# A change to a kernel

A Trainium2 kernel in raw Bass. Each change is traced through the code before it is run; then its result is given, and at the end why.

## The inputs

From the reference program:

~~~python
kernel_name = 'mk_conv_seq_d4_conv_nhwc128_d1afa3'
~~~

The reference program's inputs, by name, type and shape:

~~~text
x: float32 [4, 64, 64, 128]
L0_conv_qkv_w: float32 [128, 384]
L0_conv_qkv_b: float32 [384]
L0_conv_proj_w: float32 [128, 128]
L0_conv_proj_b: float32 [128]
L0_conv_rpb: float32 [4, 13, 13]
L0_conv_g1_w: float32 [128, 64]
L0_conv_g1_b: float32 [64]
L0_conv_g2_w: float32 [64, 1]
L0_conv_g2_b: float32 [1]
L1_conv_gn_scale: float32 [128]
L1_conv_gn_bias: float32 [128]
L1_conv_wq: float32 [128, 128]
L1_conv_bq: float32 [128]
L1_conv_wk: float32 [128, 128]
L1_conv_bk: float32 [128]
L1_conv_wv: float32 [128, 128]
L1_conv_bv: float32 [128]
L1_conv_wo: float32 [128, 128]
L1_conv_bo: float32 [128]
L2_conv_W_left: float32 [128, 128]
L2_conv_b_left: float32 [128]
L2_conv_W_right: float32 [128, 128]
L2_conv_b_right: float32 [128]
L2_conv_W_gate: float32 [128, 128]
L2_conv_b_gate: float32 [128]
L2_conv_W_eq: float32 [128, 128]
L2_conv_b_eq: float32 [128]
L2_conv_W_out: float32 [128, 128]
L2_conv_b_out: float32 [128]
L2_conv_ln_scale: float32 [128]
L2_conv_ln_bias: float32 [128]
L3_conv_Win: float32 [128, 512]
L3_conv_conv_w: float32 [256, 1, 3, 3]
L3_conv_conv_b: float32 [256]
L3_conv_Wxproj: float32 [256, 10]
L3_conv_dt_weight: float32 [4, 256, 8]
L3_conv_A_log: float32 [1024, 1]
L3_conv_D_param: float32 [1024]
L3_conv_dt_bias: float32 [1024]
L3_conv_gamma: float32 [256]
L3_conv_beta: float32 [256]
L3_conv_Wout: float32 [256, 128]
~~~

## The kernel

This version passes the check below. Parts that the changes do not touch are left out, as marked.

~~~python
from contextlib import ExitStack
import numpy as np
import concourse.bass as bass
from concourse import mybir
F32 = mybir.dt.float32
F32R = mybir.dt.float32r
ALU = mybir.AluOpType
ACT = mybir.ActivationFunctionType
AX = mybir.AxisListType
NI = 4
HW = 64
TOK = HW * HW
C = 128
def f32(t):
    return t.bitcast(F32)
class Stage:
    def __init__(self, nc, ctx, name):
        self.nc, self.ctx, self.name, self.sems = nc, ctx, name, []
    def sb(self, name, shape, dt=F32):
        return self.ctx.enter_context(self.nc.sbuf_tensor(f"{self.name}_{name}", shape, dt))
    def ps(self, name, shape, dt=F32):
        return self.ctx.enter_context(self.nc.psum_tensor(f"{self.name}_{name}", shape, dt))
    def sem(self, name):
        s = self.nc.alloc_semaphore(f"{self.name}_{name}")
        self.sems.append(s)
        return s
    def slots(self, name, n):
        return [self.sem(f"{name}{i}") for i in range(n)]
# ... lines 29 to 37 left out
class Waits:
    def __init__(self, e):
        self.e, self.seen = e, {}
    def wait_ge(self, sem, value):
        if self.seen.get(sem.num, 0) < value:
            self.seen[sem.num] = value
            self.e.wait_ge(sem, value)
def row(v, a, b):
    return v.rearrange("(a p) -> a p", a=1)[:, a:b].broadcast_to([128, b - a])
def col(v):
    return v.rearrange("(p a) -> p a", a=1)
def layer0(nc, io, vs, x1):
    with ExitStack() as ctx:
        P = Stage(nc, ctx, "l0")
        S32 = 32.0 ** -0.5
        NB = NI * 8
        N = NB * 4
        ident = P.sb("ident", [128, 128])
# ... lines 56 to 79 stand in the diff
        psO = P.ps("O", [128, 512])
        psF = P.ps("F", [128, 512])
# ... lines 82 to 95 stand in the diff
            G, i = (n + 1) // 4 + 2, (n + 1) % 4
            return [(("k", "q", "v", "hide")[i], G)] if G < NB else []
        def opening(n):
            return n // 4 + 1 if n % 4 == 0 and 2 <= n // 4 + 1 < NB else None
        early = {("q", 0): psS[:, 0, :], ("k", 0): psS[:, 1, :], ("k", 1): psS[:, 2, :], ("q", 1): psF[:], ("v", 1): psO[:]}
        before = [("q", 0), ("k", 0), ("k", 1), ("v", 0), ("q", 1), ("v", 1), ("hide", 0), ("open", 0), ("hide", 1), ("open", 1), ("k", 2)]
# ... lines 102 to 113 stand in the diff
            else:
                w.wait_ge(P_full, p_use[job] + 1)
        def emptied(w, job):
            if job in early:
                w.wait_ge(early_free, e_use[job] + 1)
            else:
                w.wait_ge(P_free, p_use[job] + 1)
        def where(n):
            G, i = divmod(n, 4)
            b, rb = divmod(G, 8)
            r0, c0 = 8 * rb, 16 * i
            return b, r0, c0, min(max(r0 - 3, 0), 50), min(max(c0 - 3, 0), 42)
        def near(G):
# ... lines 127 to 139 stand in the diff
                for x in what:
                    emptied(w, (x, G))
                if G >= 3:
                    w.wait_ge(S_full, 16 * (G - 3) + 16)
                halves = hl[:, G % 2].rearrange("p u j n -> p (u j) n")
                q_at, k_at = G % 3, 3 + G % 8
                to = slice(q_at if "q" in what else k_at, k_at + 1 if "k" in what else q_at + 1, k_at - q_at)
                for h in range(4):
                    hs = slice(32 * h, 32 * h + 32)
                    for k, (q_part, k_part) in enumerate(((0, 2), (1, 2), (0, 3))):
                        part = slice(q_part if "q" in what else k_part, k_part + 1 if "k" in what else q_part + 1, k_part - q_part)
                        e.dma_start(f32(kq[32 * k:32 * k + 32, h, to, :]), f32(halves[hs, part, :])).then_inc(landed or kq_in[G % 4], 16)
            def keep_v(G):
                b, rb = divmod(G, 8)
                emptied(w, ("v", G))
                e.dma_start(vs[b, 8 * rb:8 * rb + 8].rearrange("(t r) c d -> (r c) t d", r=2), vst[:, G % 2, :].rearrange("p (t c) -> p t c", t=4)).then_inc(v_out[G % 4], 16)
            def bring(n):
                b, r0, c0, kr, kc = where(n)
                for x in near(n // 4):
                    w.wait_ge(v_out[x % 4], 16 * (x // 4 + 1))
                if n >= 5:
                    w.wait_ge(attended, n - 4)
                for j, (o, m) in enumerate(((0, 5), (5, 5), (10, 4))):
# ... lines 163 to 181 stand in the diff
            for n in range(N + 6):
                if n + 1 < N:
                    bring(n + 1)
                if n == 1:
                    for k in range(3, 6):
                        bias(k)
                elif n in (14, 18, 22):
                    bias(6 + (n - 14) // 4)
                for what, G in jobs(n):
                    if what == "q":
# ... lines 192 to 206 stand in the diff
                if n >= 2:
# ... lines 208 to 215 stand in the diff
                    base(n - 2)
                if 0 <= n - 5 < N:
                    b, r0, c0, _, _ = where(n - 5)
                    w.wait_ge(y_done, n - 4)
                    e.dma_start(x1[b, r0:r0 + 8, c0:c0 + 16, :], ys[:, (n - 5) % 3, :]).then_inc(y_out[(n - 5) % 3], 16)
                if n + 1 < N:
                    bring(n + 1)
            for i in range(3):
                w.wait_ge(y_out[i], 16 * len(range(i, N, 3)))
# ... lines 225 to 258 stand in the diff
                G, i4, u = n // 4, n % 4, 4 * n + h
                if u >= 3:
                    w.wait_ge(scored, u - 2)
                else:
                    w.wait_ge(early_free, 3)
                for x in near(G):
                    w.wait_ge(kq_in[x % 4], 192 * (x // 4 + 1))
                if G == 1:
                    w.wait_ge(q1_in, 192)
                e.matmul(psS[:, u % 3, 0:308], kq[:, h, G % 3, 128 * i4:128 * i4 + 128], kimg[:, h, kr:kr + 14, kc:kc + 22],
                         start=True, stop=True).then_inc(S_full, 1)
            def turn(n, h):
                s, v = n % 3, 4 * n + h
                if v < 2:
                    w.wait_ge(prepared, 1)
# ... lines 274 to 284 stand in the diff
                t.then_inc(T_full, 1)
            def attend(n):
                w.wait_ge(T_odd, 2 * n + 2)
                w.wait_ge(T_even, 2 * n + 2)
                w.wait_ge(vg_in[n % 5], 48 * (n // 5 + 1))
                if n:
                    w.wait_ge(O_out, n)
                else:
                    w.wait_ge(early_free, 5)
                for j, m in enumerate((110, 110, 88)):
                    for h in range(4):
                        hs = slice(32 * h, 32 * h + 32)
                        t = e.matmul(psO[hs, 0:128], vg[0:m, n % 5, j, hs], ptb[0:m, n % 2, h, 128 * j:128 * j + 128],
# ... lines 298 to 304 stand in the diff
                for h in range(4):
                    if n < N:
                        score(n, h)
                    if 0 <= n - 2 < N:
                        turn(n - 2, h)
                    if h == 1 and 0 <= n - 4 < N:
                        w.wait_ge(normed, n - 3)
                        e.matmul(psF[:, 128:256], ot[:, n % 2, :], wp[:], start=True, stop=True).then_inc(Y_full, 1)
                if 0 <= n - 3 < N:
                    attend(n - 3)
# ... lines 315 to 324 stand in the diff
                if what in ("q", "k"):
                    t = 0 if what == "q" else 1
                    full(w, (what, G))
                    if G >= 2:
                        w.wait_ge(kq_in[(G - 2) % 4], 192 * ((G - 2) // 4 + 1))
# ... lines 330 to 342 stand in the diff
                if 0 <= n - 4 < N:
                    w.wait_ge(attended, n - 3)
                    if n >= 6:
                        w.wait_ge(Y_full, n - 5)
                    e.activation(ot[:, n % 2, :], psO[:, 0:128], ACT.Copy).then_inc(O_out, 1)
                for h in range(4):
                    if 0 <= n - 1 < N:
                        s, p = (n - 1) % 3, (n - 1) % 4
                        w.wait_ge(maxed, n)
                        e.activation(pr[:, s, h, :], pr[:, s, h, :], ACT.Exp, bias=st[:, p, 4 + h:5 + h], accum_out=st[:, p, 8 + h:9 + h]).then_inc(exped, 1)
                    if 0 <= n - 2 < N and h % 2 == 0:
                        w.wait_ge(T_full, 4 * (n - 2) + h + 1)
                        if n >= 4:
# ... lines 356 to 362 stand in the diff
                            project(what, G)
        def vector(e):
            w = Waits(e)
            def project(what, G):
                s, free = G % 2, early_free if (what, G) in early else P_free
                bank = early.get((what, G), psP[:])
                if what in ("q", "k"):
                    t = 0 if what == "q" else 1
                    w.wait_ge(hi_done, hi_use[what, G] + 1)
                    e.scalar_tensor_tensor(hl[:, s, t, 1, :], bank, cols[:, t:t + 1], f32(hl[:, s, t, 0, :]), ALU.add, ALU.subtract).then_inc(free, 1)
                elif what == "v":
                    full(w, (what, G))
                    w.wait_ge(weights, 128)
                    if G >= 2:
# ... lines 377 to 388 stand in the diff
            def score(n, h):
                b, r0, c0, kr, kc = where(n)
                cls = 3 * {0: 0, 3: 1, 6: 2}[r0 - kr] + {0: 0, 3: 1, 6: 2}[c0 - kc]
                s, u = n % 3, 4 * n + h
                w.wait_ge(S_full, u + 1)
                w.wait_ge(bias_in[cls], 16)
                if n >= 3:
                    w.wait_ge(T_full, 4 * (n - 3) + 4)
                if n >= 4:
                    w.wait_ge(summed, n - 3)
                e.tensor_tensor_reduce(pr[:, s, h, :], psS[:, u % 3, 0:308], bm[:, 4 * cls + h, :], 1.0, -3.0e38,
                                       ALU.add, ALU.max, st[:, n % 4, h:h + 1]).then_inc(scored, 1)
                if h == 3:
                    w.wait_ge(scored, u + 1)
# ... lines 403 to 411 stand in the diff
                e.tensor_tensor(ot[:, n % 2, :], psF[:, 0:128], ot[:, n % 2, :], ALU.mult).then_inc(normed, 1)
            def finish(n):
                w.wait_ge(Y_full, n + 1)
                w.wait_ge(based, n + 1)
# ... lines 416 to 422 stand in the diff
            e.tensor_scalar(wqkv[:, 0:128], wqkv[:, 0:128], S32, None, ALU.mult).then_inc(prepared, 1)
            for what, G in before[:4]:
                project(what, G)
            w.wait_ge(weights, 128)
            e.tensor_scalar(cols[:, 4:5], cols[:, 4:5], -1.0, None, ALU.mult).then_inc(prepared, 1)
            for what, G in before[4:]:
                project(what, G)
            for n in range(N + 6):
                if 0 <= n - 4 < N:
                    normalise(n - 4)
                for h in range(4):
                    if n < N:
                        score(n, h)
                    if 0 <= n - 2 < N and h % 2:
# ... lines 437 to 439 left out
                        e.tensor_copy(ptb[0:110, n % 2, h, :], psT[0:110, 1, 0:384]).then_inc(T_odd, 1)
                    if h == 1:
                        if 0 <= n - 4 < N:
                            finish(n - 4)
                        for what, G in jobs(n):
                            project(what, G)
                        if opening(n) is not None:
                            project("open", opening(n))
# ... lines 448 to 450 left out
def layer1(nc, io, x1, x1t, x2):
    with ExitStack() as ctx:
        P = Stage(nc, ctx, "l1")
        SC = float(C) ** -0.5
        STEPS = 256 * NI
        ident = P.sb("ident", [128, 128])
# ... lines 457 to 459 left out
        cols = P.sb("cols", [128, 8])
# ... lines 461 to 463 left out
        pr = P.sb("pr", [128, 5, TOK])
        qh, ql = P.sb("qh", [128, TOK], F32R), P.sb("ql", [128, TOK], F32R)
        kh, kl = P.sb("kh", [128, TOK], F32R), P.sb("kl", [128, TOK], F32R)
# ... lines 467 to 470 left out
        st = P.sb("st", [128, 5, 20])
# ... lines 472 to 474 left out
        xs = P.sb("xs", [128, 2, 128])
        ys = P.sb("ys", [128, 2, 128])
        psS = P.ps("S", [128, 3, 512])
        psT = P.ps("T", [128, 2, 512])
        psO = P.ps("O", [128, 2, 512])
        psF = P.ps("F", [128, 512])
        ident_in, x_first, weights, xc_in, xt_out = P.sem("ident_in"), P.slots("x_first", 4), P.sem("weights"), P.slots("xc_in", 2), P.slots("xt_out", 2)
        xs_in, y_out = P.slots("xs_in", 2), P.slots("y_out", 2)
        S_full, T_full, pv_done, F_full = P.sem("S_full"), P.sem("T_full"), P.sem("pv_done"), P.sem("F_full")
        S_free = P.slots("S_free", 3)
        split_hi, hi_done, exped, p_hi, o_out, rooted = (P.sem(x) for x in ("split_hi", "hi_done", "exped", "p_hi", "o_out", "rooted"))
        w_hi, w_lo, bob_done, stats, moments, affine = (P.sem(x) for x in ("w_hi", "w_lo", "bob_done", "stats", "moments", "affine"))
        maxed, p_lo, denom, y_done = (P.sem(x) for x in ("maxed", "p_lo", "denom", "y_done"))
        lo_done, biased = P.sem("lo_done"), P.sem("biased")
# ... lines 489 to 508 left out
        first = [("channels", 0, ch) for ch in range(8)] + [("moments", 0, k) for k in range(3)]
# ... lines 510 to 513 left out
        def bank(*use):
# ... lines 515 to 546 left out
        for job in first:
# ... lines 548 to 574 left out
        def xc_wait(w, *use):
# ... lines 576 to 583 left out
            else:
                w.wait_ge(stats, n + 1)
                xt_wait(w, *divmod(n, 8))
        def sync(e):
            w = Waits(e)
            e.dma_start(ident[:], io["ident"]).then_inc(ident_in, 16)
# ... lines 590 to 597 left out
            for step in steps:
                for job in at.get(step, ()):
                    what, b, *a = job
                    if what == "raw":
                        i = xc_use[job][0]
                        xc_wait(w, *job)
# ... lines 604 to 607 left out
                    elif what == "norm" and b:
                        i = xc_use[job][0]
                        xc_wait(w, *job)
                        xt_wait(w, b, a[0])
                        e.dma_start(xc[:, i], x1t[b, :, 512 * a[0]:512 * a[0] + 512]).then_inc(xc_in[i], 16)
                if 0 <= step < STEPS and step % 16 == 15:
                    G = step // 16
                    for q in range(2):
                        n = 2 * (G % 16) + q
                        if G:
                            w.wait_ge(y_done, 2 * G - 1 + q)
                        e.dma_start(xs[:, q, :], x1[G // 16, 2 * n:2 * n + 2].rearrange("r c d -> (r c) d")).then_inc(xs_in[q], 16)
                if step % 16 == 3 and step > 16:
                    G = step // 16 - 1
                    for q in range(2):
                        n = 2 * (G % 16) + q
                        w.wait_ge(y_done, 2 * G + q + 1)
                        e.dma_start(x2[G // 16, 2 * n:2 * n + 2].rearrange("r c d -> (r c) d"), ys[:, q, :]).then_inc(y_out[q], 16)
            for q in range(2):
                w.wait_ge(y_out[q], 16 * 16 * NI)
        def tensor(e):
# ... lines 629 to 674 left out
            w.wait_ge(weights, 176)
            e.matmul(psF[:, 0:128], cols[:, 4:5].broadcast_to([128, 128]), wraw[:, 3, :], start=True, stop=True).then_inc(F_full, 1)
            for k in (1, 2):
                fold(0, k)
            for step in steps:
# ... lines 680 to 721 left out
                if step % 16 == 3 and step > 16:
                    G = step // 16 - 1
                    w.wait_ge(o_out, G + 1)
                    if G:
                        w.wait_ge(y_done, 2 * G)
# ... lines 727 to 731 left out
        def scalar(e):
# ... lines 733 to 744 left out
            def normal(b, ch, kind):
# ... lines 746 to 753 left out
                e.activation(nh[:, z % 2, :], xc[:, i] if b else first_x[:, 512 * ch:512 * ch + 512], ACT.Identity, bias=g[:, 8:9], scale=g[:, 7:8]).then_inc(split_hi, 1)
            def product(b, ch, kind):
                sl = slice(512 * ch, 512 * ch + 512)
                if kind == 0:
                    for k, name, dh in ((1, "k", kh), (0, "q", qh)):
# ... lines 759 to 762 left out
                        e.activation(dh[:, sl], psS[:, bk, :], ACT.Identity, bias=cols[:, k:k + 1]).then_inc(hi_done, 1)
# ... lines 764 to 769 left out
            for dst, src in ((grp[:], io["group"]), (wraw[:, 0, :], io["L1_conv_wq"]), (wraw[:, 1, :], io["L1_conv_wk"]),
# ... lines 771 to 773 left out
                e.dma_start(dst, src, allow_slow_non_contiguous=True).then_inc(weights, 16)
# ... lines 775 to 806 left out
        def vector(e):
# ... lines 808 to 849 left out
            def product(b, ch, kind):
                sl = slice(512 * ch, 512 * ch + 512)
# ... lines 852 to 938 left out
def layer2(nc, io, x2, x3t, K, V):
    with ExitStack() as ctx:
        P = Stage(nc, ctx, "l2")
        N = 8 * NI
        ident = P.sb("ident", [128, 128])
        wts = P.sb("wts", [128, 5, 128])
        cols = P.sb("cols", [128, 8])
# ... lines 946 to 959 left out
        psG = P.ps("G", [128, 512])
        psR = P.ps("R", [128, 8])
        psO = P.ps("O", [128, 2, 512])
        psX = P.ps("X", [128, 2, 512])
        weights, conv_weights, x_in, out = P.sem("weights"), P.sem("conv_weights"), [P.slots(f"x_in{s}_", 2) for s in range(3)], P.slots("out", 2)
        ident_in, x_first = P.sem("ident_in"), P.slots("x_first", 4)
        X_full, G_full, A_full, R_full, O_full = (P.sem(n) for n in ("X_full", "G_full", "A_full", "R_full", "O_full"))
# ... lines 967 to 976 left out
        def sync(e):
# ... lines 978 to 987 left out
            def fetch(b):
                for hf in range(0 if b else 1, 2):
                    if b >= 3:
                        w.wait_ge(X_full, X_use["turn", 8 * (b - 3) + 7] + 1)
                    e.dma_start(x[:, b % 3, 16 * hf:16 * hf + 16, :], x2[b, 32 * hf:32 * hf + 32].rearrange("(t r) c d -> (r c) t d", r=2)).then_inc(x_in[b % 3][hf], 16)
# ... lines 993 to 1218 left out
        self.dtw = tile("dtw", [128, NI * 256], F32R)
        self.sel = tile("sel", [128, 2, 128], F32R)
# ... lines 1221 to 1236 left out
def convolve(nc, x3t, zs, ub, K, V):
    with ExitStack() as ctx:
        P = Stage(nc, ctx, "l3a")
# ... lines 1240 to 1248 left out
        planes, acc, D, sel = K.planes, K.acc, K.D, K.sel
# ... lines 1250 to 1255 left out
        full, D_full, B_full = P.sem("full"), P.sem("D_full"), P.sem("B_full")
        free = P.slots("free", 5)
# ... lines 1258 to 1264 left out
        def bank(what, g):
# ... lines 1266 to 1269 left out
        def sync(e):
# ... lines 1271 to 1282 left out
            for g in range(N + 2):
# ... lines 1284 to 1292 left out
                if 0 < g <= N:
                    bb, c0 = divmod(g - 1, 8)
                    w.wait_ge(d_done, g)
                    e.dma_start(f32(D[32 * bb:32 * bb + 28, 512 * c0:512 * c0 + 512]), f32(dm[:, (g - 1) % 2, :])).then_inc(d_out[(g - 1) % 2], 16)
                if g >= 2:
                    bb, c0 = divmod(g - 2, 8)
# ... lines 1299 to 1308 left out
        def tensor(e):
# ... lines 1310 to 1319 left out
            def centre(g):
# ... lines 1321 to 1323 left out
                for h, what in enumerate(("b0", "b1", "z0", "z1")):
                    X = claim(what, g)
                    hs = slice(128 * h, 128 * h + 128)
                    products(X, [(wh[:, hs], xh[:, rr, 1:65]), (wl[:, hs], xh[:, rr, 1:65]), (wh[:, hs], xl[:, rr, 1:65])]).then_inc(full, 1)
            def outer(g, h):
                ch, hs = g % 8, slice(128 * h, 128 * h + 128)
                X = claim(f"o{h}", g)
# ... lines 1331 to 1398 left out
        def vector(e):
# ... lines 1400 to 1405 left out
            def taps(g, h):
# ... lines 1407 to 1420 left out
            def small(g):
# ... lines 1422 to 1429 left out
                e.tensor_scalar(dl[:], dl[:], mk[:, 0:1], None, ALU.mult).then_inc(parts, 1)
# ... lines 1431 to 1434 left out
                e.scalar_tensor_tensor(dm[:, j, :], f32(dh[:]), mk[:, 1:2], dl[:], ALU.mult, ALU.add).then_inc(d_done, 1)
            def scale(g):
                for h in range(2):
# ... lines 1438 to 1440 left out
                    e.tensor_tensor(u, psB[:], u, ALU.mult).then_inc(times_B, 1)
# ... lines 1442 to 1454 left out
        def gpsimd(e):
            w = Waits(e)
            for g in range(N):
                b, ch = divmod(g, 8)
                for h in range(2):
                    o = part(acc[:, h, :], b, ch)
                    w.wait_ge(activated, 2 * g + h + 1)
                    if b == 0:
                        e.tensor_scalar(o, u_of(g, h), cD[:, h:h + 1], None, ALU.mult).then_inc(skipped, 1)
                    else:
                        w.wait_ge(skipped, 2 * g + h)
                        e.tensor_scalar(dv[:], u_of(g, h), cD[:, 2 * b + h:2 * b + h + 1], None, ALU.mult).then_inc(skip_v, 1)
                        w.wait_ge(skip_v, 2 * (g - 8) + h + 1)
                        e.tensor_tensor(o, o, turned(dv[:], b), ALU.add).then_inc(skipped, 1)
        P.run(sync, tensor, scalar, vector, gpsimd)
def scan(nc, io, zs, yz, ub, out, K):
    with ExitStack() as ctx:
        P = Stage(nc, ctx, "l3b")
        P.sems += K.turned_out
        M, B, N = 64 * NI, 6, 8 * NI
        planes, acc, D, dtw, sel = K.planes, K.acc, K.D, K.dtw, K.sel
        cA = K.cc[:, 0:8]
        ident = P.sb("ident", [128, 128])
# ... lines 1478 to 1485 left out
        psC = P.ps("C", [128, 2, 512])
# ... lines 1487 to 1489 left out
        ident_in, wide_in, u_in, z_in, y_out = P.sem("ident_in"), P.sem("wide_in"), P.slots("u_in", 4), P.slots("z_in", 4), P.slots("y_out", 4)
        weights, y_in, o_out = P.sem("weights"), P.slots("y_in", B), P.slots("o_out", 3)
        d_full, C_full, X_full, W_full, T_full, O_full = (P.sem(x) for x in ("d_full", "C_full", "X_full", "W_full", "T_full", "O_full"))
        soft, decayed = P.sem("soft"), P.sem("decayed")
        A_ready, rooted, scaled = P.sem("A_ready"), P.sem("rooted"), P.sem("scaled")
        zeroed, scanned, c_done, gated = (P.sem(x) for x in ("zeroed", "scanned", "c_done", "gated"))
        prepared, stats, moments, spread, inv = (P.sem(x) for x in ("prepared", "stats", "moments", "spread", "inv"))
        dued, added, biased = P.sem("dued"), P.sem("added"), P.sem("biased")
# ... lines 1498 to 1501 left out
        first, second, gates = {}, {}, {}
# ... lines 1503 to 1525 left out
        def sync(e):
            w = Waits(e)
            def load_y(f):
                n, c = divmod(f, 8)
                j = 16 * n + 8 + c
                w.wait_ge(y_out[j % 4], 16 * (j // 4 + 1))
# ... lines 1532 to 1537 left out
            def load(p):
                n, h, a4, c = unit(2 * p)
                c0 = 6 - c if n % 2 else c
# ... lines 1541 to 1544 left out
                e.dma_start(U[:, p % 4, :], ub[n // 2, h, a4, :, 512 * c0:512 * c0 + 1024]).then_inc(u_in[p % 4], 16)
# ... lines 1546 to 1548 left out
            def fetch(j):
                k, c = divmod(j, 8)
                if j >= 4:
                    w.wait_ge(y_out[j % 4], 16 * (j // 4))
                e.dma_start(tZ[:, j % 4, :], zs[k // 2, k % 2, :, 512 * c:512 * c + 512]).then_inc(z_in[j % 4], 16)
# ... lines 1554 to 1556 left out
            for n in range(NI):
                rows = slice(32 * n, 32 * n + 32)
                e.dma_start(f32(dtwide[rows, n, :]), f32(dtw[rows, :])).then_inc(wide_in, 16)
                e.dma_start(f32(selwide[rows, n, :]), f32(sel[rows, 1, :])).then_inc(wide_in, 16)
            e.dma_start(ident[:], io["ident"]).then_inc(ident_in, 16)
            for dst, src in ((cg[:, 0:2], io["L3_conv_gamma"].rearrange("(h p) -> p h", p=128)), (cg[:, 2:4], io["L3_conv_beta"].rearrange("(h p) -> p h", p=128)),
                             (wo[:], io["L3_conv_Wout"].rearrange("(h p) d -> p h d", p=128))):
                e.dma_start(dst, src, allow_slow_non_contiguous=True).then_inc(weights, 16)
            for T in times:
# ... lines 1566 to 1572 left out
                if T - 1 in gates:
# ... lines 1574 to 1576 left out
                    e.dma_start(yz[k // 2, k % 2, :, 512 * c:512 * c + 512], tZ[:, j % 4, :]).then_inc(y_out[j % 4], 16)
# ... lines 1578 to 1592 left out
        def tensor(e):
# ... lines 1594 to 1603 left out
            for T in times:
                if T + 1 < M:
# ... lines 1606 to 1608 left out
                    if T + 1 < NARROW:
                        rows = slice(32 * a4, 32 * a4 + 32)
                        e.matmul(psC[:, (T + 1) % 2, :], sel[rows, 1, :], part(D[rows, :], n, c), start=True, stop=True).then_inc(C_full, 1)
# ... lines 1612 to 1614 left out
                for m in deltas(T):
                    n, h, a4, c = unit(m)
                    cols = slice(256 * a4 + 128 * h, 256 * a4 + 128 * h + 128)
                    if m < NARROW:
                        rows = slice(32 * n, 32 * n + 32)
                        e.matmul(claim(("d", m)), dtw[rows, cols], part(D[rows, :], a4, c), start=True, stop=True).then_inc(d_full, 1)
                    else:
                        w.wait_ge(wide_in, 128)
                        e.matmul(claim(("d", m)), dtwide[:, n, cols], part(D[:], a4, c), start=True, stop=True).then_inc(d_full, 1)
                if T in second:
                    j = second[T]
                    k, c = divmod(j, 8)
                    e.matmul(psd[:, use["X", j] % 2, :], ident[:], part(acc[:, k % 2, :], k // 2, c), start=False, stop=True).then_inc(X_full, 1)
                if T in first:
# ... lines 1629 to 1633 left out
                    X = claim(("X", j))
                    e.matmul(X, ident[:], part(planes[:, k % 2, 0, :], 0, c), start=True, stop=False)
                    e.matmul(X, ident[:], part(planes[:, k % 2, 1, :], 2, c), start=False, stop=False)
                if T == PREPARE:
                    w.wait_ge(prepared, 3)
                    X = claim(("W", 0))
# ... lines 1640 to 1663 left out
        def scalar(e):
            w = Waits(e)
            for b in range(0, M, B):
# ... lines 1667 to 1672 left out
                if b == 0:
                    e.activation(cA, cA, ACT.Exp).then_inc(A_ready, 1)
                    w.wait_ge(A_ready, 1)
                    e.activation(cA, cA, ACT.Copy, scale=-1.0).then_inc(A_ready, 1)
                    w.wait_ge(A_ready, 2)
                for m in batch:
# ... lines 1679 to 1682 left out
                    e.activation(psL[:, m % 4, :], tT[:, m % (2 * B), :], ACT.Exp, scale=cA[:, 2 * a4 + h:2 * a4 + h + 1]).then_inc(decayed, 1)
# ... lines 1684 to 1698 left out
        def vector(e):
# ... lines 1700 to 1702 left out
            for T in times:
                if 0 <= T < M:
# ... lines 1705 to 1711 left out
                    e.tensor_tensor_scan(G, psL[:, T % 4, :], G, tU[:, (T - 1) % 3, 511:512] if c else 0.0, ALU.mult, ALU.add).then_inc(scanned, 1)
# ... lines 1713 to 1724 left out
                    e.tensor_tensor(E, psC[:, T % 2, :], G, ALU.mult).then_inc(c_done, 1)
                if T == PREPARE - 2:
                    w.wait_ge(weights, 48)
                    for h in range(2):
                        e.tensor_scalar(gw[:, h, :], wo[:, h, :], cg[:, h:h + 1], None, ALU.mult).then_inc(prepared, 1)
# ... lines 1730 to 1737 left out
                if 0 <= f < N:
# ... lines 1739 to 1747 left out
                    e.tensor_scalar(rs[:, f % 2, 0, :], mv[:, f % 2, :, 1], 1.0e-5, None, ALU.add).then_inc(spread, 1)
                f = T - M - 3
                if 0 <= f < N:
# ... lines 1751 to 1753 left out
                    e.reciprocal(rs[:, f % 2, 2, :], rs[:, f % 2, 1, :]).then_inc(inv, 1)
                if T in gates:
# ... lines 1756 to 1758 left out
                    e.tensor_tensor(tZ[:, j % 4, :], psd[:, use["X", j] % 2, :], tZ[:, j % 4, :], ALU.mult).then_inc(gated, 1)
        def gpsimd(e):
            w = Waits(e)
            for T in times:
                m = T + 1
                if m < M:
# ... lines 1765 to 1772 left out
                    e.tensor_tensor(tU[:, m % 3, :], tT[:, m % (2 * B), :], u, ALU.mult).then_inc(dued, 1)
                m = T - 1
                if 0 <= m < M and unit(m)[2] % 2:
                    n, h, a4, c = unit(m)
                    k = 2 * n + h
                    o = part(planes[:, k % 2, a4 // 2, :], 1, c)
                    w.wait_ge(c_done, m + 1)
                    e.tensor_tensor(o, o, tE[:, odd(m) % 3, :], ALU.add).then_inc(added, 1)
            for f in range(N):
                w.wait_ge(prepared, 6)
                w.wait_ge(scaled, f + 1)
# ... lines 1784 to 1790 stand in the diff
USED += ["L3_conv_" + k for k in ("Win", "conv_b", "Wxproj", "A_log", "D_param", "dt_bias", "gamma", "beta", "Wout")]
def layout3(a):
    o = {}
    o["taps"] = np.ascontiguousarray(a["L3_conv_conv_w"].reshape(256, 9).T)
    o["wx28"] = np.ascontiguousarray(a["L3_conv_Wxproj"][:, list(range(8)) * 3 + [8, 8, 9, 9]])
    dtw = np.zeros((NI, 32, NI, 256), np.float32)
    for k in range(3):
        dtw[:, 8 * k:8 * k + 8] = a["L3_conv_dt_weight"].transpose(0, 2, 1)[:, :, None]
    dtw[:, 28:30] = a["L3_conv_dt_bias"].reshape(NI, 256)
    o["dtw"] = dtw.reshape(128, NI * 256)
    sel = np.zeros((NI, 32, 2, 128), np.float32)
    sel[:, 24:26, 0] = 1.0
    sel[:, 26:28, 1] = 1.0
    o["sel"] = sel.reshape(128, 2, 128)
    low = np.zeros((128, 4), np.float32)
    low[[*range(8, 16), 25, 27], 0] = 1.0
    low.reshape(NI, 32, 4)[:, 16:24, 2] = 1.0
    low[29::32, 2] = 1.0
    low[:, 1::2] = 1.0 - low[:, 0::2]
    o["low"] = low
    o["ident"] = np.eye(128, dtype=np.float32)
    return o
def layout(inputs):
    a = {k: np.asarray(v) for k, v in inputs.items()}
    a["xT"] = np.ascontiguousarray(a["x"].reshape(NI, TOK, C).transpose(0, 2, 1))
    rpb = np.pad(a["L0_conv_rpb"].reshape(4, 169), ((0, 0), (0, 1)), constant_values=-1.0e30)
    q = np.arange(128)
    key = np.arange(308)
    rp = []
    for dr in (0, 3, 6):
        for dc in (0, 3, 6):
            def axis(d, n, size):
                i = np.arange(n) + d
                start = {0: np.maximum(i - 3, 0), 3: i - 3, 6: np.minimum(i - 3, size - 7)}[d]
                return i, start
            ri, rs = axis(dr, 8, 14)
            ci, cs = axis(dc, 16, 22)
            qi, qs, pi, ps = ri[q // 16], rs[q // 16], ci[q % 16], cs[q % 16]
            kr, kc = key // 22, key % 22
            inside = ((kr >= qs[:, None]) & (kr < qs[:, None] + 7) & (kc >= ps[:, None]) & (kc < ps[:, None] + 7))
# ... lines 1831 to 1836 stand in the diff
    a["ident"] = np.eye(128, dtype=np.float32)
    return a
def program(nc, io, out):
    x1 = nc.dram_tensor("x1", [NI, HW, HW, C], F32).ap()
    x1t = nc.dram_tensor("x1t", [NI, C, TOK], F32).ap()
    x2 = nc.dram_tensor("x2", [NI, HW, HW, C], F32).ap()
    x3t = nc.dram_tensor("x3t", [NI, C, TOK], F32).ap()
    vs = nc.dram_tensor("vs", [NI, HW, HW, C], F32).ap()
    ub = nc.dram_tensor("ub", [2, 2, NI, C, TOK], F32).ap()
    zs = nc.dram_tensor("zs", [NI, 2, C, TOK], F32).ap()
    yz = nc.dram_tensor("yz", [NI, 2, C, TOK], F32).ap()
    layer0(nc, io, vs, x1)
    layer1(nc, io, x1, x1t, x2)
    with ExitStack() as ctx:
        K = Carried(nc, ctx)
        with ExitStack() as before:
            V = Kernels(nc, before)
            layer2(nc, io, x2, x3t, K, V)
            convolve(nc, x3t, zs, ub, K, V)
        scan(nc, io, zs, yz, ub, out, K)
def kernel(**inputs):
# ... lines 1858 to 1861 left out
    arrays, io = {}, {}
    for name in USED:
        v = np.ascontiguousarray(a[name])
        arrays[f"in_{name}"] = v
        io[name] = nc.dram_tensor(f"in_{name}", v.shape, mybir.dt.from_np(v.dtype), kind="ExternalInput").ap()
    out = nc.dram_tensor("out_0", (NI, HW, HW, C), F32, kind="ExternalOutput").ap()
    program(nc, io, out)
    r = run_bass_kernel_spmd(nc, [arrays], core_ids=[0])
    return r.results[0]["out_0"]
~~~

## The check

Each version is built for the chip and then run in the instruction-level simulator with its race detector on. The run must end, and the outputs must be finite and agree with the reference within bounds. A version can fail by a data race, a semaphore race, a deadlock, NaN or inf, wrong values, a read of memory that it has not written, or a refusal by the build. The simulator fills memory that was never written with NaN and refuses most reads of bytes that still belong to an earlier tile.

## Change 1, to the kernel above

~~~diff
--- before.py
+++ after.py
@@ -56,24 +56,26 @@
         wqkv = P.sb("wqkv", [128, 384])
         wp = P.sb("wp", [128, 128])
         g1w = P.sb("g1w", [128, 64])
-        g2w = P.sb("g2w", [64, 1])
+        g1b, g2w = P.sb("g1b", [128, 64]), P.sb("g2w", [128, 64])
         cols = P.sb("cols", [128, 8])
         bvb = P.sb("bvb", [128, 128])
         pbb = P.sb("pbb", [128, 128])
         bm = P.sb("bm", [128, 36, 308])
         kq = P.sb("kq", [96, 4, 11, 512], F32R)
         hl = P.sb("hl", [128, 2, 2, 2, 512], F32R)
-        xn = P.sb("xn", [128, 3, 512])
+        xn = P.sb("xn", [128, 2, 512])
+        xq = P.sb("xq", [128, 2, 512])
         vst = P.sb("vst", [128, 2, 512])
-        gt = P.sb("gt", [64, 512])
+        gt = P.sb("gt", [128, 256])
         gate = P.sb("gate", [128, 3, 4 * NB])
         pr = P.sb("pr", [128, 3, 4, 308])
         vg = P.sb("vg", [128, 5, 3, 128])
-        st = P.sb("st", [128, 4, 16])
+        st = P.sb("st", [128, 4, 12])
+        rx = P.sb("rx", [128, 2, 128])
         ptb = P.sb("ptb", [128, 2, 4, 384])
         ot = P.sb("ot", [128, 2, 128])
         tg = P.sb("tg", [128, 2, 128])
-        xs = P.sb("xs", [128, 7, 128])
+        xs = P.sb("xs", [128, 6, 128])
         ys = P.sb("ys", [128, 3, 128])
         psS = P.ps("S", [128, 3, 512])
         psT = P.ps("T", [128, 2, 512])
@@ -82,14 +84,15 @@
         psP = P.ps("P", [128, 512])
         kimg = kq[:, :, 3:11, :].rearrange("p a b (h w) -> p a (b h) w", w=HW)
         first, weights, bias_in = P.sem("first"), P.sem("weights"), P.slots("bias_in", 9)
-        xn_in, kq_in, v_out = P.slots("xn_in", 3), P.slots("kq_in", 4), P.slots("v_out", 4)
+        xn_in, xq_in, kq_in, v_out = P.slots("xn_in", 2), P.slots("xq_in", 2), P.slots("kq_in", 4), P.slots("v_out", 4)
         q1_in = P.sem("q1_in")
-        vg_in, xs_in, y_out = P.slots("vg_in", 5), P.slots("xs_in", 7), P.slots("y_out", 3)
+        vg_in, xs_in, y_out = P.slots("vg_in", 5), P.slots("xs_in", 6), P.slots("y_out", 3)
         early_full, P_full, S_full, T_full, R_full, Y_full, attended = (
             P.sem(x) for x in ("early_full", "P_full", "S_full", "T_full", "R_full", "Y_full", "attended"))
         hi_done, exped, opened_out, T_even, O_out = (P.sem(x) for x in ("hi_done", "exped", "opened_out", "T_even", "O_out"))
         prepared, early_free, scored, maxed, T_odd = (P.sem(x) for x in ("prepared", "early_free", "scored", "maxed", "T_odd"))
         summed, normed, gate_den, gated, y_done = P.sem("summed"), P.sem("normed"), P.sem("gate_den"), P.sem("gated"), P.sem("y_done")
+        weighted, opening_in = P.sem("weighted"), P.sem("opening_in")
         P_free = P.sem("P_free")
         opened, based = P.sem("opened"), P.sem("based")
         def jobs(n):
@@ -102,12 +105,10 @@
         e_use = {job: i for i, job in enumerate(early)}
         p_use, hi_use = {}, {}
         for job in before + [j for n in range(N + 6) for j in jobs(n)]:
-            if job not in early:
+            if job not in early and job[0] != "open":
                 p_use[job] = len(p_use)
             if job[0] in ("q", "k"):
                 hi_use[job] = len(hi_use)
-        def blocks(t):
-            return t.rearrange("p (r i c) -> p i r c", r=8, i=4)
         def full(w, job):
             if job in early:
                 w.wait_ge(early_full, e_use[job] + 1)
@@ -127,13 +128,18 @@
             return [x for x in (G - 1, G, G + 1) if x >= 0 and x // 8 == G // 8]
         def sync(e):
             w = Waits(e)
-            def fetch(G):
+            def fetch_rows(G):
                 b, rb = divmod(G, 8)
-                s, sl = G % 3, slice(512 * rb, 512 * rb + 512)
-                if G >= 3:
-                    for what in ("k", "q", "v", "hide"):
-                        full(w, (what, G - 3))
-                e.dma_start(xn[:, s, :], io["xT"][b, :, sl]).then_inc(xn_in[s], 16)
+                if G >= 2:
+                    for what in ("k", "v"):
+                        full(w, (what, G - 2))
+                e.dma_start(xn[:, G % 2, :], io["xT"][b, :, 512 * rb:512 * rb + 512]).then_inc(xn_in[G % 2], 16)
+            def fetch_blocks(G):
+                b, rb = divmod(G, 8)
+                if G >= 2:
+                    for what in ("q", "hide"):
+                        full(w, (what, G - 2))
+                e.dma_start(xq[:, G % 2, :], io["xB"][b, :, 512 * rb:512 * rb + 512]).then_inc(xq_in[G % 2], 16)
             def bias(k):
                 e.dma_start(bm[:, 4 * k:4 * k + 4, :], io["rpbx"][4 * k:4 * k + 4].rearrange("k p n -> p k n")).then_inc(bias_in[k], 16)
             def stack(G, what=("q", "k"), landed=None):
@@ -163,19 +169,23 @@
                     e.dma_start(vg[0:22 * m, n % 5, j, :], vs[b, kr + o:kr + o + m, kc:kc + 22, :]).then_inc(vg_in[n % 5], 16)
             for dst, src in ((wqkv[:], io["L0_conv_qkv_w"]), (cols[:, 0:3], io["L0_conv_qkv_b"].rearrange("(t p) -> p t", p=128))):
                 e.dma_start(dst, src, allow_slow_non_contiguous=True).then_inc(first, 16)
-            for G in range(3):
-                fetch(G)
-            for dst, src in ((bvb[:], row(io["L0_conv_qkv_b"], 256, 384)), (g1w[:], io["L0_conv_g1_w"]), (g2w[:], io["L0_conv_g2_w"]),
-                             (cols[0:64, 3:4], col(io["L0_conv_g1_b"])), (cols[:, 4:5], row(io["L0_conv_g2_b"], 0, 1)),
+            for G in range(2):
+                fetch_rows(G)
+                fetch_blocks(G)
+            for dst, src in ((bvb[:], row(io["L0_conv_qkv_b"], 256, 384)), (g1w[:], io["L0_conv_g1_w"]), (g2w[:], row(io["L0_conv_g2_w"].rearrange("a b -> (a b)"), 0, 64)),
+                             (g1b[:], row(io["L0_conv_g1_b"], 0, 64)), (cols[:, 4:5], row(io["L0_conv_g2_b"], 0, 1)),
                              (ident[:], io["ident"]), (wp[:], io["L0_conv_proj_w"]), (pbb[:], row(io["L0_conv_proj_b"], 0, 128))):
                 e.dma_start(dst, src, allow_slow_non_contiguous=True).then_inc(weights, 16)
             bias(0)
             stack(0)
             stack(1, ("k",))
+            fetch_rows(2)
+            fetch_blocks(2)
             keep_v(0)
             keep_v(1)
             stack(1, ("q",), q1_in)
-            fetch(3)
+            fetch_rows(3)
+            fetch_blocks(3)
             bias(1)
             bring(0)
             bias(2)
@@ -192,15 +202,17 @@
                         stack(G)
                     elif what == "v":
                         keep_v(G)
+                        if G + 2 < NB:
+                            fetch_rows(G + 2)
                     elif what == "hide" and G + 2 < NB:
-                        fetch(G + 2)
+                        fetch_blocks(G + 2)
         def gpsimd(e):
             w = Waits(e)
             def bring(n):
                 b, r0, c0, _, _ = where(n)
-                if n >= 7:
-                    w.wait_ge(y_done, n - 6)
-                e.dma_start(xs[:, n % 7, :], io["x"][b, r0:r0 + 8, c0:c0 + 16, :]).then_inc(xs_in[n % 7], 16)
+                if n >= 6:
+                    w.wait_ge(y_done, n - 5)
+                e.dma_start(xs[:, n % 6, :], io["x"][b, r0:r0 + 8, c0:c0 + 16, :]).then_inc(xs_in[n % 6], 16)
             def base(n):
                 w.wait_ge(gated, n // 4 + 1)
                 w.wait_ge(weights, 128)
@@ -208,8 +220,8 @@
                     w.wait_ge(based, n - 1)
                 e.tensor_scalar(tg[:, n % 2, :], pbb[:], gate[:, 2, n:n + 1], None, ALU.mult).then_inc(opened, 1)
                 w.wait_ge(opened, n + 1)
-                w.wait_ge(xs_in[n % 7], 16 * (n // 7 + 1))
-                e.tensor_tensor(xs[:, n % 7, :], xs[:, n % 7, :], tg[:, n % 2, :], ALU.add).then_inc(based, 1)
+                w.wait_ge(xs_in[n % 6], 16 * (n // 6 + 1))
+                e.tensor_tensor(xs[:, n % 6, :], xs[:, n % 6, :], tg[:, n % 2, :], ALU.add).then_inc(based, 1)
             bring(0)
             for n in range(N + 6):
                 if 0 <= n - 2 < N:
@@ -225,34 +237,32 @@
         def tensor(e):
             w = Waits(e)
             def project(what, G):
-                s = G % 3
+                s = G % 2
                 if (what, G) in early:
                     bank, done = early[what, G], early_full
                 else:
                     bank, done = psP[:], P_full
                     if p_use[what, G]:
                         w.wait_ge(P_free, p_use[what, G])
-                if what in ("q", "k"):
-                    w.wait_ge(xn_in[s], 16 * (G // 3 + 1))
+                if what in ("q", "hide"):
+                    w.wait_ge(xq_in[s], 16 * (G // 2 + 1))
+                else:
+                    w.wait_ge(xn_in[s], 16 * (G // 2 + 1))
+                if what == "q":
                     w.wait_ge(prepared, 3)
-                    if what == "q":
-                        e.matmul(bank, wqkv[:, 0:128], blocks(xn[:, s, :]), start=True, stop=True).then_inc(done, 1)
-                    else:
-                        e.matmul(bank, wqkv[:, 128:256], xn[:, s, :], start=True, stop=True).then_inc(done, 1)
+                    e.matmul(bank, wqkv[:, 0:128], xq[:, s, :], start=True, stop=True).then_inc(done, 1)
+                elif what == "k":
+                    w.wait_ge(first, 32)
+                    e.matmul(bank, wqkv[:, 128:256], xn[:, s, :], start=True, stop=True).then_inc(done, 1)
                 elif what == "v":
-                    w.wait_ge(xn_in[s], 16 * (G // 3 + 1))
                     w.wait_ge(first, 32)
                     for k in range(4):
                         t = e.matmul(bank[:, 128 * k:128 * k + 128], xn[:, s, 128 * k:128 * k + 128], wqkv[:, 256:384], start=True, stop=True)
                     t.then_inc(done, 1)
-                elif what == "hide":
-                    w.wait_ge(xn_in[s], 16 * (G // 3 + 1))
+                else:
                     w.wait_ge(weights, 128)
-                    e.matmul(bank[0:64, :], g1w[:], blocks(xn[:, s, :]), start=True, stop=True).then_inc(done, 1)
-                else:
-                    w.wait_ge(P_free, p_use["hide", G] + 1)
                     for k in range(4):
-                        t = e.matmul(bank[:, k:k + 1], gt[:, 128 * k:128 * k + 128], g2w[:], start=True, stop=True)
+                        t = e.matmul(bank[:, 64 * k:64 * k + 64], xq[:, s, 128 * k:128 * k + 128], g1w[:], start=True, stop=True)
                     t.then_inc(done, 1)
             def score(n, h):
                 b, r0, c0, kr, kc = where(n)
@@ -274,11 +284,6 @@
                     w.wait_ge(weights, 128)
                 else:
                     w.wait_ge(T_odd if h % 2 else T_even, v // 2)
-                G = opening(n + 2) if h == 0 else None
-                if G is not None:
-                    w.wait_ge(P_free, p_use["hide", G] + 1)
-                    for k in range(4):
-                        e.matmul(psT[:, 0, 384 + k:385 + k], gt[:, 128 * k:128 * k + 128], g2w[:], start=True, stop=True)
                 w.wait_ge(exped, v + 1)
                 for j, (o, m) in enumerate(((0, 110), (110, 110), (220, 88))):
                     t = e.transpose(psT[0:m, h % 2, 128 * j:128 * j + 128], pr[:, s, h, o:o + m], ident[:])
@@ -298,7 +303,8 @@
                                      start=(j == 0), stop=(j == 2), tile_position=(0, 32 * h))
                 t.then_inc(attended, 1)
             for what, G in before:
-                project(what, G)
+                if what != "open":
+                    project(what, G)
             for n in range(N + 6):
                 for what, G in jobs(n):
                     project(what, G)
@@ -315,10 +321,7 @@
                     w.wait_ge(summed, n - 2)
                     if n >= 4:
                         w.wait_ge(y_done, n - 3)
-                    for h in range(4):
-                        t = e.matmul(psF[32 * h:32 * h + 32, 0:128], st[:, (n - 3) % 4, 12 + h:13 + h].broadcast_to([128, 32]), ident[:],
-                                     start=True, stop=True, tile_position=(0, 32 * h))
-                    t.then_inc(R_full, 1)
+                    e.matmul(psF[:, 0:128], rx[:, (n - 3) % 2, :], ident[:], start=True, stop=True).then_inc(R_full, 1)
         def scalar(e):
             w = Waits(e)
             def project(what, G):
@@ -330,13 +333,10 @@
                     if G == 3:
                         w.wait_ge(q1_in, 192)
                     e.activation(hl[:, G % 2, t, 0, :], early.get((what, G), psP[:]), ACT.Identity, bias=cols[:, t:t + 1]).then_inc(hi_done, 1)
-                elif what == "hide":
-                    full(w, (what, G))
+                elif what == "open":
                     w.wait_ge(prepared, 4)
-                    e.activation(gt[:], psP[0:64, :], ACT.Relu, bias=cols[0:64, 3:4]).then_inc(P_free, 1)
-                elif what == "open":
-                    full(w, (what, G))
-                    e.activation(gate[:, 0, 4 * G:4 * G + 4], psP[:, 0:4], ACT.Exp, bias=cols[:, 4:5], scale=-1.0).then_inc(P_free, 1)
+                    w.wait_ge(opening_in, G + 1)
+                    e.activation(gate[:, 0, 4 * G:4 * G + 4], gate[:, 0, 4 * G:4 * G + 4], ACT.Exp, bias=cols[:, 4:5], scale=-1.0).then_inc(opened_out, 1)
             for what, G in before:
                 project(what, G)
             for n in range(N + 6):
@@ -356,7 +356,7 @@
                             w.wait_ge(attended, n - 3)
                         G = opening(n) if h == 0 else None
                         if G is not None:
-                            e.activation(gate[:, 0, 4 * G:4 * G + 4], psT[:, 0, 384:388], ACT.Exp, bias=cols[:, 4:5], scale=-1.0).then_inc(opened_out, 1)
+                            project("open", G)
                         e.activation(ptb[0:110, n % 2, h, :], psT[0:110, 0, 0:384], ACT.Copy).then_inc(T_even, 1)
                     if h == 0:
                         for what, G in jobs(n):
@@ -377,12 +377,18 @@
                         w.wait_ge(v_out[(G - 2) % 4], 16 * ((G - 2) // 4 + 1))
                     e.tensor_tensor(vst[:, s, :].rearrange("p (k c) -> p k c", k=4), bank.rearrange("p (k c) -> p k c", k=4),
                                     bvb[:].rearrange("p (a c) -> p a c", a=1).broadcast_to([128, 4, 128]), ALU.add).then_inc(free, 1)
+                elif what == "hide":
+                    t, per = gt[:].rearrange("p (k c) -> p k c", k=4), lambda v: v.rearrange("p (a c) -> p a c", a=1).broadcast_to([128, 4, 64])
+                    full(w, (what, G))
+                    w.wait_ge(weights, 128)
+                    e.tensor_tensor(t, bank[:, 0:256].rearrange("p (k c) -> p k c", k=4), per(g1b[:]), ALU.add).then_inc(free, 1)
+                    w.wait_ge(P_free, p_use[what, G] + 1)
+                    e.scalar_tensor_tensor(t, t, 0.0, per(g2w[:]), ALU.max, ALU.mult).then_inc(weighted, 1)
+                    w.wait_ge(weighted, G + 1)
+                    e.tensor_reduce(gate[:, 0, 4 * G:4 * G + 4], t, AX.X, ALU.add).then_inc(opening_in, 1)
                 elif what == "open":
                     sl = slice(4 * G, 4 * G + 4)
-                    if G < 2:
-                        emptied(w, (what, G))
-                    else:
-                        w.wait_ge(opened_out, G - 1)
+                    w.wait_ge(opened_out, G + 1)
                     e.tensor_scalar(gate[:, 1, sl], gate[:, 0, sl], 1.0, None, ALU.add).then_inc(gate_den, 1)
                     w.wait_ge(gate_den, G + 1)
                     e.reciprocal(gate[:, 2, sl], gate[:, 1, sl]).then_inc(gated, 1)
@@ -403,9 +409,10 @@
                     e.tensor_scalar(st[:, n % 4, 4:8], st[:, n % 4, 0:4], -1.0, None, ALU.mult).then_inc(maxed, 1)
             def invert(n):
                 w.wait_ge(exped, 4 * n + 4)
-                if n >= 4:
-                    w.wait_ge(R_full, n - 3)
-                e.reciprocal(st[:, n % 4, 12:16], st[:, n % 4, 8:12]).then_inc(summed, 1)
+                if n >= 2:
+                    w.wait_ge(R_full, n - 1)
+                e.reciprocal(rx[:, n % 2, :].rearrange("p (h c) -> p h c", h=4),
+                             st[:, n % 4, 8:12].rearrange("p (h a) -> p h a", a=1).broadcast_to([128, 4, 32])).then_inc(summed, 1)
             def normalise(n):
                 w.wait_ge(O_out, n + 1)
                 w.wait_ge(R_full, n + 1)
@@ -416,7 +423,7 @@
                 w.wait_ge(gated, n // 4 + 1)
                 if n >= 3:
                     w.wait_ge(y_out[n % 3], 16 * (n // 3))
-                e.scalar_tensor_tensor(ys[:, n % 3, :], psF[:, 128:256], gate[:, 2, n:n + 1], xs[:, n % 7, :], ALU.mult, ALU.add).then_inc(y_done, 1)
+                e.scalar_tensor_tensor(ys[:, n % 3, :], psF[:, 128:256], gate[:, 2, n:n + 1], xs[:, n % 6, :], ALU.mult, ALU.add).then_inc(y_done, 1)
             e.memset(psT[:], 0.0).then_inc(prepared, 1)
             w.wait_ge(first, 32)
             e.tensor_scalar(cols[:, 0:1], cols[:, 0:1], S32, None, ALU.mult).then_inc(prepared, 1)
@@ -1784,7 +1791,7 @@
                 o = tE[:, f % 3, :].rearrange("p (t c) -> p t c", t=4)
                 e.tensor_tensor(o, o, bw[:].rearrange("p (a c) -> p a c", a=1).broadcast_to([128, 4, 128]), ALU.add).then_inc(biased, 1)
         P.run(sync, tensor, scalar, vector, gpsimd)
-USED = ["x", "xT", "ident", "rpbx", "group", "taps", "dtw", "sel", "wx28", "low"]
+USED = ["x", "xT", "xB", "ident", "rpbx", "group", "taps", "dtw", "sel", "wx28", "low"]
 USED += ["L0_conv_" + k for k in ("qkv_w", "qkv_b", "proj_w", "proj_b", "g1_w", "g1_b", "g2_w", "g2_b")]
 USED += ["L1_conv_" + k for k in ("gn_scale", "gn_bias", "wq", "bq", "wk", "bk", "wv", "bv", "wo", "bo")]
 USED += ["L2_conv_" + k for k in ("W_left", "b_left", "W_right", "b_right", "W_gate", "b_gate", "W_eq", "b_eq", "W_out", "b_out", "ln_scale", "ln_bias")]
@@ -1831,6 +1838,7 @@
             br = np.clip(kr[None] - qi[:, None] + 6, 0, 12)
             bc = np.clip(kc[None] - pi[:, None] + 6, 0, 12)
             rp.append(rpb[:, np.where(inside, 13 * br + bc, 169)])
+    a["xB"] = np.ascontiguousarray(a["xT"].reshape(NI, C, 8, 8, 4, 16).transpose(0, 1, 2, 4, 3, 5).reshape(NI, C, TOK))
     a["rpbx"] = np.ascontiguousarray(np.concatenate(rp))
     a["group"] = (np.kron(np.eye(32), np.ones((4, 4))) / 4).astype(np.float32)
     a.update(layout3(a))
~~~

### Trace

1. Hunks in order.
 - Buffers: `g1b`, `g2w` [128,64]; `xn` 3→2 slots, new `xq` 2 slots; `gt` [128,256]; `st` 16→12 columns; new `rx` [128,2,128]; `xs` 7→6.
 - Semaphores: `xn_in` 2, `xq_in` 2, `xs_in` 6, new `weighted`, `opening_in`. "open" leaves `p_use`; `blocks` goes.
 - sync: `fetch` splits into `fetch_rows` and `fetch_blocks`; weight loads change.
 - gpsimd: `xs` modulus 6.
 - tensor: hide becomes four matmuls into `psP`; open matmuls go; one R matmul from `rx`.
 - scalar: hide branch removed, open works in place on `gate`. vector: new hide, open, `invert`.
 - host: `xB`.

2. Space, layer 0, bytes per partition. Unchanged: ident 512, wqkv 1536, wp 512, g1w 256, cols 32, bvb 512, pbb 512, bm 44352, kq 90112, hl 16384, vst 4096, gate 1536, pr 14784, vg 7680, ptb 12288, ot 1024, tg 1024, ys 1536 = 198688. New set: g1b 256, g2w 256, gt 1024, xn 4096, xq 4096, st 192, rx 1024, xs 3072 = 14016. Total 212704. The Trainium skill's SBUF page gives about 208 KiB usable, about 212,800 bytes. That leaves about 100 bytes, and every size is a multiple of 32. It fits unless the builder holds more for itself, which the printed lines do not show.

3. Layout of `xB`: the reshape (8 rb, 8 r, 4 i, 16 c) with transpose to (rb, i, r, c) puts block i of row group rb at 512·rb + 128·i + 16·r + c. The old `blocks` gave the order i, r, c. `score` slices q by `128 * i4`, so it agrees. Hide's matmul k puts block k's tokens on partitions, and the reduce gives column 4G+k, as `gate[:, 2, n:n + 1]` needs.

4. `P_free` counts. `p_use`: v0=0, hide0=1, hide1=2, k2=3, q2=4, v2=5, hide2=6. The vector queue runs q0,k0,k1,v0,q1,v1,hide0,open0,hide1,open1,k2. Every `P_free` increment is now on vector, in that order. Hide0's add makes the value 2, and its own wait `p_use[what, G] + 1` is 2. The old scalar increments and the open increments left together with their `p_use` entries. `e_use` is untouched, so `early_free` thresholds 3 and 5 hold.

5. Startup for deadlock. `fetch_rows(2)` needs k0 (`early_full` 2) and v0 (`P_full` 1). `fetch_blocks(2)` needs hide0 (`P_full` 2), which needs `P_free` 1 from vector v0 and `weights` 128: eight DMAs, all issued before. Tensor q1 and v1 ahead of it use `psF`, `psO` and slot 1, already fetched. `fetch_blocks(3)` needs hide1, so `P_free` 2 from hide0's add. Vector open0 waits `opened_out` 1; scalar open0 waits `opening_in` 1, produced just before on vector, and `prepared` 4, produced before `before[4:]`. Scalar q1 is ahead of open0 and depends on neither. The start gets through.

6. Slots of `xn` and `xq`. Readers of `xn` are k and v; readers of `xq` are q and hide. Each fetch of G waits both readers of G−2. In the loop, v2 at n=1 issues `fetch_rows(4)`; hide2 at n=2 issues `fetch_blocks(4)`. Tensor k4 comes at n=7 and q4 at n=8. The last are v29 and hide29, fetching G=31. Tensor waits 16·(G//2+1), and the next DMA on that semaphore starts only after those readers ended, so increments do not mix.

7. Can k read `wqkv` too early with `first` 32 instead of `prepared` 3? Vector scales only `wqkv[:, 0:128]`; k reads 128:256. Disjoint bytes.

8. Vector hide: add, then `max`/`mult` after the `P_free` wait, then reduce after `weighted` G+1. Each same-engine read-after-write has the semaphore that the Trainium skill's VectorE page demands. Could hide G+1 overwrite `gt` while the reduce of G reads? Open G lies between (n=4G−4 against hide G+1 at n=4G−2; open0 before hide1), and `w.wait_ge(opened_out, G + 1)` follows scalar's `opening_in` wait, so the reduce is complete.

9. Loop opening: G=2 at n=4. Scalar h=0 waits `opening_in` 3, given by vector hide2 at n=2. Vector open2 at n=4, h=1 waits `opened_out` 3 from scalar h=0, which needs only `T_full` 9, already within reach after tensor `score(4,0)`. At the last, G=31: hide at n=118, open at n=120. `base` and `finish` read `gated` later. The exp of −x−b with `scale=-1.0` and negated `cols[:, 4:5]` keeps the sigmoid.

10. Operands. `g2w` and `g1b` as broadcast rows match the form of `bvb`. `per(...)` has shape [128,4,64] with step 0, one PSUM tensor input at most. `tensor_reduce(out, t, AX.X, ALU.add)` reduces 64 innermost to [128,4], fp32. The argument order cannot be compared with a printed use. Hide's four matmuls each have `start=True` and disjoint columns with no accumulation, so cleared bits do no harm.

11. `rx`: R output [m,n] = rx[n,m], so partition 32h+c holds 1/sum of head h, as the four tiled matmuls did. Columns 12:16 of `st` have no printed reader left. `invert(n)` waits `R_full` n−1, meaning R(n−2) ended: the right slot. Deadlock? Tensor does R(n−3) at the end of iteration n, needing `summed` n−2 and `y_done` n−3. The call of `invert` is in left-out lines. `normalise` opens the printed vector iteration and the h loop is mostly printed, so an end-of-iteration call is consistent: `invert(n-1)` would need R(n−3), whose inputs (scores, `finish(n-4)`, `T_odd` of n−3) are all issued earlier on vector. `invert(n-2)` is looser still. No cycle there; the exact call is not visible.

12. `rx` hazards: matmul waits `summed`; the next writer waits `R_full`. `psF` columns keep the `y_done` wait.

13. `xs` modulus 6: gpsimd iteration n waits `y_done` n−4 for the store, then `bring(n+1)` waits n+1−5 = n−4, the same value. At n=5, slot 0 is refilled after `finish(0)`. `base` waits on `xs_in` for 16·(n//6+1), and `finish` uses the same slot, n % 6.

14. Removed waits: turn's `P_free` wait guarded only `gt` for the removed matmuls, and `psT` columns 384:388 have no user now. Scalar's `prepared` 4 remains in open.

15. Weighing: no fault was found on any printed schedule. The riskiest new accesses are `rx` double buffering, closed by `w.wait_ge(R_full, n - 1)`, and the SBUF margin of about 100 bytes. The forecast is that it passes, with a build refusal over space or the reduce call as the remaining risk.

Verdict before the run: it passes the check (chance of passing: 84 in 100).

### Result

The version passed the check. It also gave the right result on a Trainium2 chip.

## Why change 1 passed

A near version deadlocked:

~~~text
DeadlockException: Deadlock detected!
simulate(): machine quiescent with 13 timeline(s) still parked — deadlock:
  Core 0: DVE waits for ACT, ACT waits for PE, PE waits for DVE.
  Core 0: DVE is stuck at I-9626 (TensorScalarPtr, kernel.py:395): l0_opened_out (Sem147) is 0 and must be >= 1. ACT I-7892 (Activation, kernel.py:341) would add 1, but comes 24 instructions after I-7854, where ACT is stuck; 29 more instructions would add to it.
[cut]
~~~

From that version to this one:

~~~diff
--- before.py
+++ after.py
@@ -110,6 +110,4 @@
             if job[0] in ("q", "k"):
                 hi_use[job] = len(hi_use)
-        def blocks(t):
-            return t.rearrange("p (r i c) -> p i r c", r=8, i=4)
         def full(w, job):
             if job in early:
@@ -341,6 +339,5 @@
                     e.activation(gate[:, 0, 4 * G:4 * G + 4], gate[:, 0, 4 * G:4 * G + 4], ACT.Exp, bias=cols[:, 4:5], scale=-1.0).then_inc(opened_out, 1)
             for what, G in before:
-                if what != "open":
-                    project(what, G)
+                project(what, G)
             for n in range(N + 6):
                 if 0 <= n - 4 < N:
~~~

The place where this could most easily break is the start of the opening. It now passes from vector's reduce (`opening_in`) to scalar's in-place Exp (`opened_out`), and back to vector's `w.wait_ge(opened_out, G + 1)`.

For G = 0 and 1 the only scalar producer is the plain loop `for what, G in before:` with `project(what, G)`. `opening(n)` first returns 2, at n=4. Tensor rightly skips "open", since it has no matmul there.

The near version put the same skip on scalar. Vector's open0 then waits for `l0_opened_out` 1, as the message says. The increment it names, with 29 more, makes 30, which is G = 2 to 31 from the main loop.

The circle is likely this. Vector stops before hide1, so `P_free` stays at 2. Tensor's k2 needs 3, because `p_use` of k2 is 3. Scalar waits for k2's bank to fill. The message names DVE, ACT and PE but not the PE and ACT waits.

In the passing version scalar runs open0 and open1 in `before`, each after `w.wait_ge(opening_in, G + 1)`, whose reduce stands earlier on vector. The rule is from the code: every awaited count needs a producer that is not queued behind the waiter's own dependents.

The trace in hindsight. The forecast was right. Step 5 decided it: "scalar open0 waits `opening_in` 1, produced just before on vector".

Step 9 is false in "which needs only `T_full` 9". At n=4 scalar also passes `w.wait_ge(attended, n - 3)`, value 1, and `w.wait_ge(maxed, n)`, value 4, before that Exp. Both are met by earlier work, so the conclusion holds.

Step 4 is loose in "left together with their `p_use` entries". Only "open" leaves `p_use`; each "hide" keeps its entry, and its `P_free` increment moves from scalar's Relu to vector's add. Each entry still has one increment, so the counts in that step stand.

Step 11 rested on left-out lines for the call of `invert`, and step 10 left the argument order of `tensor_reduce` open. The pass settles both for this version, and also step 2's question whether 212704 bytes fit. The chip's right result agrees.

To carry over. When a job list shared by several engines loses its work on one engine, check for each other engine whether it still must run that job. Count the producers of each awaited semaphore from the first value, including the prologue jobs that the main loop never reaches.
